# Clearing the PSUM window banks of the edge aggregation: per-step PE zero matmuls replaced by a ScalarE zero write after the copy-out

A Trainium2 kernel in raw Bass, reviewed for correctness before it was run.

## The reference

~~~python
import numpy as np
import jax
import jax.numpy as jnp
def _softmax(x, axis=-1):
    return jax.nn.softmax(x, axis=axis)
def _gelu(x):
    return jax.nn.gelu(x, approximate=True)
def _silu(x):
    return jax.nn.silu(x)
def _sigmoid(x):
    return jax.nn.sigmoid(x)
def _layernorm(x, axis=-1, eps=1e-05):
    m = jnp.mean(x, axis=axis, keepdims=True)
    v = jnp.var(x, axis=axis, keepdims=True)
    return (x - m) / jnp.sqrt(v + eps)
def _scatter_add(tgt, idx, src, axis=0):
    return tgt.at[idx].add(src)
def _segment_sum(src, seg, n):
    return jax.ops.segment_sum(src, seg, n)
kernel_name = 'mk_gps_d1_gnn_r8_f2d083'
def setup_inputs(seed: int=0):
    np.random.seed(seed)
    _w = jnp.asarray
    def _rec_inputs():
        import jax
        import jax.numpy as jnp
        _gk = jax.random.key(seed)
        x = -0.0003713 + 1 * jax.random.normal(jax.random.fold_in(_gk, 1), (6250, 256), jnp.float32)
        src = jax.random.randint(jax.random.fold_in(_gk, 2), (100000,), 0, 6250, jnp.int32)
        dst = jnp.minimum((6250 * jax.random.uniform(jax.random.fold_in(_gk, 3), (100000,)) ** 2.0).astype(jnp.int32), 49999)
        _o = jnp.argsort(dst, stable=True)
        src = src[_o]
        dst = dst[_o]
        edge_type_4 = jax.random.randint(jax.random.fold_in(_gk, 12), (100000,), 0, 4, jnp.int32)
        return (x, src, dst, edge_type_4)
    x, src, dst, edge_type_4 = _rec_inputs()
    def _L0_gnn_setup():
        import jax, jax.numpy as jnp
        import numpy as np
        N = 6250
        E = 100000
        IN = 256
        H = 4
        C = 64
        NUM_EDGE_TYPES = 4
        key = jax.random.key(seed)
        ks = jax.random.split(key, 12)
        s = 1.0 / np.sqrt(IN)
        return {'x': jax.random.normal(ks[0], (N, IN), jnp.float32), 'edge_index': jax.random.randint(ks[1], (2, E), 0, N, jnp.int64), 'edge_type_ids': jax.random.randint(ks[2], (E,), 0, NUM_EDGE_TYPES, jnp.int64), 'edge_emb': jax.random.normal(ks[3], (NUM_EDGE_TYPES, IN), jnp.float32), 'Wq': jax.random.uniform(ks[4], (IN, H * C), jnp.float32, -s, s), 'bq': jnp.zeros((H * C,), jnp.float32), 'Wk': jax.random.uniform(ks[5], (IN, H * C), jnp.float32, -s, s), 'bk': jnp.zeros((H * C,), jnp.float32), 'Wv': jax.random.uniform(ks[6], (IN, H * C), jnp.float32, -s, s), 'bv': jnp.zeros((H * C,), jnp.float32), 'Ws': jax.random.uniform(ks[7], (IN, H * C), jnp.float32, -s, s), 'bs': jnp.zeros((H * C,), jnp.float32)}
    _L0_gnn_all = _L0_gnn_setup()
    _L0_gnn_in = {k: v for k, v in _L0_gnn_all.items() if k in ('edge_emb', 'Wq', 'bq', 'Wk', 'bk', 'Wv', 'bv', 'Ws', 'bs')}
    del _L0_gnn_all
    def _L0_mix_setup():
        import jax, jax.numpy as jnp
        import numpy as np
        DIM = 256
        HEADS = 4
        HEAD_DIM = DIM // HEADS
        MLP_HIDDEN = DIM * 3
        B, N = (8, 512)
        EPS = 1e-05
        def _layernorm(x, g, b):
            mu = jnp.mean(x, axis=-1, keepdims=True)
            var = jnp.mean(jnp.square(x - mu), axis=-1, keepdims=True)
            return (x - mu) * jax.lax.rsqrt(var + EPS) * g + b
        key = jax.random.key(seed)
        ks = jax.random.split(key, 8)
        s = 0.02
        return {'x': jax.random.normal(ks[0], (B, N, DIM), dtype=jnp.float32), 'w_qkv': jax.random.normal(ks[1], (DIM, 3 * DIM), dtype=jnp.float32) * s, 'b_qkv': jnp.zeros((3 * DIM,), dtype=jnp.float32), 'norm_g': jnp.ones((DIM,), dtype=jnp.float32), 'norm_b': jnp.zeros((DIM,), dtype=jnp.float32), 'w_fc1': jax.random.normal(ks[2], (DIM, MLP_HIDDEN), dtype=jnp.float32) * s, 'b_fc1': jnp.zeros((MLP_HIDDEN,), dtype=jnp.float32), 'w_fc2': jax.random.normal(ks[3], (MLP_HIDDEN, DIM), dtype=jnp.float32) * s, 'b_fc2': jnp.zeros((DIM,), dtype=jnp.float32)}
    _L0_mix_all = _L0_mix_setup()
    _L0_mix_in = {k: v for k, v in _L0_mix_all.items() if k in ('w_qkv', 'b_qkv', 'norm_g', 'norm_b', 'w_fc1', 'b_fc1', 'w_fc2', 'b_fc2')}
    del _L0_mix_all
    def _L0_ffn_setup():
        import jax, jax.numpy as jnp
        import numpy as np
        BN_EPS = 0.001
        def _bn(h, g, b, m, v):
            return g * (h - m) * jax.lax.rsqrt(v + BN_EPS) + b
        key = jax.random.key(seed)
        ks = jax.random.split(key, 8)
        B, F, Df = (256, 64, 256)
        E, H, D = (8, 256, 256)
        s1 = 1.0 / np.sqrt(Df)
        s2 = 1.0 / np.sqrt(H)
        return {'x': jax.random.normal(ks[0], (B, F, Df), jnp.float32), 'Wr': jax.random.normal(ks[1], (Df, E), jnp.float32) * s1, 'br': jnp.zeros((E,), jnp.float32), 'W1': jax.random.normal(ks[2], (E, Df, H), jnp.float32) * s1, 'b1': jnp.zeros((E, H), jnp.float32), 'g1': jnp.ones((E, H), jnp.float32), 'be1': jnp.zeros((E, H), jnp.float32), 'm1': jnp.zeros((E, H), jnp.float32), 'v1': jnp.ones((E, H), jnp.float32), 'W2': jax.random.normal(ks[3], (E, H, H), jnp.float32) * s2, 'b2': jnp.zeros((E, H), jnp.float32), 'g2': jnp.ones((E, H), jnp.float32), 'be2': jnp.zeros((E, H), jnp.float32), 'm2': jnp.zeros((E, H), jnp.float32), 'v2': jnp.ones((E, H), jnp.float32), 'Wo': jax.random.normal(ks[4], (E, H, D), jnp.float32) * s2, 'bo': jnp.zeros((E, D), jnp.float32)}
    _L0_ffn_all = _L0_ffn_setup()
    _L0_ffn_in = {k: v for k, v in _L0_ffn_all.items() if k in ('Wr', 'br', 'W1', 'b1', 'g1', 'be1', 'm1', 'v1', 'W2', 'b2', 'g2', 'be2', 'm2', 'v2', 'Wo', 'bo')}
    del _L0_ffn_all
    return {'x': x, 'src': src, 'dst': dst, 'edge_type_4': edge_type_4, 'L0_gnn_edge_emb': _L0_gnn_in['edge_emb'], 'L0_gnn_Wq': _L0_gnn_in['Wq'], 'L0_gnn_bq': _L0_gnn_in['bq'], 'L0_gnn_Wk': _L0_gnn_in['Wk'], 'L0_gnn_bk': _L0_gnn_in['bk'], 'L0_gnn_Wv': _L0_gnn_in['Wv'], 'L0_gnn_bv': _L0_gnn_in['bv'], 'L0_gnn_Ws': _L0_gnn_in['Ws'], 'L0_gnn_bs': _L0_gnn_in['bs'], 'L0_mix_w_qkv': _L0_mix_in['w_qkv'], 'L0_mix_b_qkv': _L0_mix_in['b_qkv'], 'L0_mix_norm_g': _L0_mix_in['norm_g'], 'L0_mix_norm_b': _L0_mix_in['norm_b'], 'L0_mix_w_fc1': _L0_mix_in['w_fc1'], 'L0_mix_b_fc1': _L0_mix_in['b_fc1'], 'L0_mix_w_fc2': _L0_mix_in['w_fc2'], 'L0_mix_b_fc2': _L0_mix_in['b_fc2'], 'L0_ffn_Wr': _L0_ffn_in['Wr'], 'L0_ffn_br': _L0_ffn_in['br'], 'L0_ffn_W1': _L0_ffn_in['W1'], 'L0_ffn_b1': _L0_ffn_in['b1'], 'L0_ffn_g1': _L0_ffn_in['g1'], 'L0_ffn_be1': _L0_ffn_in['be1'], 'L0_ffn_m1': _L0_ffn_in['m1'], 'L0_ffn_v1': _L0_ffn_in['v1'], 'L0_ffn_W2': _L0_ffn_in['W2'], 'L0_ffn_b2': _L0_ffn_in['b2'], 'L0_ffn_g2': _L0_ffn_in['g2'], 'L0_ffn_be2': _L0_ffn_in['be2'], 'L0_ffn_m2': _L0_ffn_in['m2'], 'L0_ffn_v2': _L0_ffn_in['v2'], 'L0_ffn_Wo': _L0_ffn_in['Wo'], 'L0_ffn_bo': _L0_ffn_in['bo']}
def reference(x, src, dst, edge_type_4, L0_gnn_edge_emb, L0_gnn_Wq, L0_gnn_bq, L0_gnn_Wk, L0_gnn_bk, L0_gnn_Wv, L0_gnn_bv, L0_gnn_Ws, L0_gnn_bs, L0_mix_w_qkv, L0_mix_b_qkv, L0_mix_norm_g, L0_mix_norm_b, L0_mix_w_fc1, L0_mix_b_fc1, L0_mix_w_fc2, L0_mix_b_fc2, L0_ffn_Wr, L0_ffn_br, L0_ffn_W1, L0_ffn_b1, L0_ffn_g1, L0_ffn_be1, L0_ffn_m1, L0_ffn_v1, L0_ffn_W2, L0_ffn_b2, L0_ffn_g2, L0_ffn_be2, L0_ffn_m2, L0_ffn_v2, L0_ffn_Wo, L0_ffn_bo):
    import jax
    import jax.numpy as jnp
    def _L0_gnn_ref(x, edge_index, edge_type_ids, edge_emb, Wq, bq, Wk, bk, Wv, bv, Ws, bs):
        import jax, jax.numpy as jnp
        import numpy as np
        N = 6250
        E = 100000
        IN = 256
        H = 4
        C = 64
        NUM_EDGE_TYPES = 4
        src, dst = (edge_index[0], edge_index[1])
        ef = edge_emb[edge_type_ids]
        esum = jax.ops.segment_sum(ef, src, num_segments=N)
        cnt = jax.ops.segment_sum(jnp.ones((ef.shape[0], 1), ef.dtype), src, num_segments=N)
        x = x + esum / jnp.maximum(cnt, 1.0)
        q = (x @ Wq + bq).reshape(N, H, C)
        k = (x @ Wk + bk).reshape(N, H, C)
        v = (x @ Wv + bv).reshape(N, H, C)
        alpha = jnp.sum(q[dst] * k[src], axis=-1) / jnp.sqrt(jnp.float32(C))
        amax = jax.ops.segment_max(alpha, dst, num_segments=N)
        amax = jnp.where(jnp.isfinite(amax), amax, 0.0)
        a = jnp.exp(alpha - amax[dst])
        denom = jax.ops.segment_sum(a, dst, num_segments=N) + 1e-16
        wv = jax.ops.segment_sum(a[:, :, None] * v[src], dst, num_segments=N)
        out = wv / denom[:, :, None]
        return out.reshape(N, H * C) + (x @ Ws + bs)
    def _L0_mix_ref(x, w_qkv, b_qkv, norm_g, norm_b, w_fc1, b_fc1, w_fc2, b_fc2):
        import jax, jax.numpy as jnp
        import numpy as np
        DIM = 256
        HEADS = 4
        HEAD_DIM = DIM // HEADS
        MLP_HIDDEN = DIM * 3
        B, N = (8, 512)
        EPS = 1e-05
        def _layernorm(x, g, b):
            mu = jnp.mean(x, axis=-1, keepdims=True)
            var = jnp.mean(jnp.square(x - mu), axis=-1, keepdims=True)
            return (x - mu) * jax.lax.rsqrt(var + EPS) * g + b
        Bx, Nx, C = x.shape
        scale = HEAD_DIM ** (-0.5)
        qkv = (x @ w_qkv + b_qkv).reshape(Bx, Nx, 3, HEADS, HEAD_DIM)
        qkv = jnp.transpose(qkv, (2, 0, 3, 1, 4))
        q, k, v = (qkv[0], qkv[1], qkv[2])
        k = k * scale
        attn = jnp.einsum('bhnd,bhne->bhde', k, v)
        attn = jax.nn.softmax(attn, axis=-1)
        xf = jnp.einsum('bhde,bhne->bhnd', attn, q)
        xf = jnp.transpose(xf, (0, 2, 1, 3)).reshape(Bx, Nx, C)
        x = x + xf
        h = _layernorm(x, norm_g, norm_b)
        h = jax.nn.gelu(h @ w_fc1 + b_fc1, approximate=False) @ w_fc2 + b_fc2
        return x + h
    def _L0_ffn_ref(x, Wr, br, W1, b1, g1, be1, m1, v1, W2, b2, g2, be2, m2, v2, Wo, bo):
        import jax, jax.numpy as jnp
        import numpy as np
        BN_EPS = 0.001
        def _bn(h, g, b, m, v):
            return g * (h - m) * jax.lax.rsqrt(v + BN_EPS) + b
        feat = jnp.mean(x, axis=0)
        w = jax.nn.softmax(feat @ Wr + br, axis=-1)
        h = jnp.einsum('bfd,edh->bfeh', x, W1) + b1
        h = jax.nn.relu(_bn(h, g1, be1, m1, v1))
        h = jnp.einsum('bfeh,ehk->bfek', h, W2) + b2
        h = jax.nn.relu(_bn(h, g2, be2, m2, v2))
        y = jnp.einsum('bfeh,ehd->bfed', h, Wo) + bo
        return jnp.einsum('bfed,fe->bfd', y, w)
    edge_index = jnp.stack([src, dst])
    xn = _layernorm(x, axis=-1)
    x = x + _L0_gnn_ref(xn, edge_index, edge_type_4, L0_gnn_edge_emb, L0_gnn_Wq, L0_gnn_bq, L0_gnn_Wk, L0_gnn_bk, L0_gnn_Wv, L0_gnn_bv, L0_gnn_Ws, L0_gnn_bs) + _L0_mix_ref(xn[None], L0_mix_w_qkv, L0_mix_b_qkv, L0_mix_norm_g, L0_mix_norm_b, L0_mix_w_fc1, L0_mix_b_fc1, L0_mix_w_fc2, L0_mix_b_fc2)[0]
    x = x + _L0_ffn_ref(_layernorm(x, axis=-1)[None], L0_ffn_Wr, L0_ffn_br, L0_ffn_W1, L0_ffn_b1, L0_ffn_g1, L0_ffn_be1, L0_ffn_m1, L0_ffn_v1, L0_ffn_W2, L0_ffn_b2, L0_ffn_g2, L0_ffn_be2, L0_ffn_m2, L0_ffn_v2, L0_ffn_Wo, L0_ffn_bo)[0]
    return x
_drawn_inputs = setup_inputs
def setup_inputs(seed=0):
    import zlib
    import numpy as np
    out = dict(_drawn_inputs(seed))
    spreads = {'L0_gnn_bq': (0.0, 0.8),
     'L0_gnn_bk': (0.0, 0.8),
     'L0_gnn_bv': (0.0, 0.1),
     'L0_gnn_bs': (0.0, 0.1),
     'L0_mix_b_qkv': (0.0, 0.1),
     'L0_mix_norm_g': (1.0, 0.6),
     'L0_mix_norm_b': (0.0, 0.8),
     'L0_mix_b_fc1': (0.0, 0.593),
     'L0_mix_b_fc2': (0.0, 0.1),
     'L0_ffn_br': (0.0, 0.504),
     'L0_ffn_b1': (0.0, 0.678),
     'L0_ffn_g1': (1.0, 0.6),
     'L0_ffn_be1': (0.0, 0.688),
     'L0_ffn_m1': (0.0, 0.67),
     'L0_ffn_v1': (1.0, 0.6),
     'L0_ffn_b2': (0.0, 0.486),
     'L0_ffn_g2': (1.0, 0.6),
     'L0_ffn_be2': (0.0, 0.509),
     'L0_ffn_m2': (0.0, 0.497),
     'L0_ffn_v2': (1.0, 0.6),
     'L0_ffn_bo': (0.0, 0.36)}
    factors = {}
    for name, (base, spread) in spreads.items():
        noise = np.random.default_rng([zlib.crc32(name.encode()), seed]).standard_normal(out[name].shape)
        drawn = base * np.exp(spread * noise) if base else spread * noise
        out[name] = jnp.asarray(drawn.astype(out[name].dtype))
    for name, factor in factors.items():
        out[name] = (out[name] * factor).astype(out[name].dtype)
    return out
~~~

## The kernel before

This version passed the check below.

Parts that the change does not touch are left out, as marked.

~~~python
from contextlib import ExitStack
import concourse.bass as bass
from concourse import mybir
ALU = mybir.AluOpType
ACT = mybir.ActivationFunctionType
AX_X = mybir.AxisListType.X
F32 = mybir.dt.float32
BF16 = mybir.dt.bfloat16
F32R = mybir.dt.float32r
I32 = mybir.dt.int32
U32 = mybir.dt.uint32
P = 128
BIG_NEG = -1.0e30
FAR = 1 << 20
def ds(start, size):
    return bass.ds(start, size)
def gps_layer_kernel(nc, x, src, dst, etype, edge_emb, Wq, bq, Wk, bk, Wv, bv, Ws, bs,
                     w_qkv, b_qkv, norm_g, norm_b, w_fc1, b_fc1, w_fc2, b_fc2,
                     Wr, br, W1, b1, g1, be1, m1, v1, W2, b2, g2, be2, m2, v2, Wo, bo, out):
    N, D = x.shape
    E = src.shape[0]
    NTYPE = edge_emb.shape[0]
    H, C = 4, 64
    NW = -(-N // P)
    TAIL = N - (NW - 1) * P
    ET = -(-E // P)
    G = 8
    NS = -(-(ET + NW) // G) * G
    NB = -(-NS // P)
    NSP = NB * P
    NGR = NS // G
    AC = D + H
    HT = -(-ET // (2 * G)) * 2 * G
    NK = NW * NTYPE
    EPS = 1e-5
    MH = w_fc1.shape[1]
    NE = W1.shape[0]
    FE = E // P
    FB = FE // P
    FR = FE - FB * P
    EREST = E - FE * P
    TG = 2
    T4 = 4
    FGROUPS = [3] + [T4] * ((NW - 9) // T4) + [3, 3]
    NFG = len(FGROUPS)
    FSTART = [sum(FGROUPS[:g]) for g in range(NFG)]
    assert sum(FGROUPS) == NW
    WT = T4 * D
    NG = (NW - 1) // TG
    NM = MH // P
    QT = 4
    QW = QT * P
    NQ = -(-NW // QT)
    NF = D // P
    HG = G // 2
    NHF = 2 * NGR
    PIECES = 8
    NPOS = NW + HG
    X0 = NPOS * AC - NW * D
    SL = 2 * D + H
    KP = 16
    KEYS = 5
    KVS = 6
    CELLS = 21
    LOT = (CELLS + 1) * AC
    CH = 8
    CS = CH * HG
    NCH = NHF // CH
    LAG = CH + 3
    WL = H * (CS + 1)
    SHIFT = 3
    U = 2 * KP
    TURNS = NHF // U
    LAST = NHF + LAG + 1
    assert NW % 7 == 0 and NW == NG * TG + 1 and NE == 8 and NHF % CH == 0 and KP % CH == 0 and U % PIECES == 0
    assert TURNS * U // PIECES == NG and (NG + 1) * PIECES + SHIFT < NHF and CS * H <= P
    HI = HT // (2 * G)
    HA, HB, HI1, HI3, HX = 5, 11, 15, 18, 24
    assert HI1 < HI3 < HX < HI and G == 8
    CREDIT = 2
    ORDER_GAPS, ORDER_FLAG, SLOT_KEYS, SLOT_COLS, SLOT_ROW, X_VAR, X_SHIFT, GRAM_ZERO = range(1, 9)
# ... lines 82 to 94 left out
    srcS = nc.dram_tensor("edges_src", [(ET + 1) * P], I32, kind="Internal").ap()
    dstS = nc.dram_tensor("edges_dst", [(ET + 1) * P], I32, kind="Internal").ap()
    srcT = nc.dram_tensor("sorted_src", [ET * P], I32, kind="Internal").ap()
    dstT = nc.dram_tensor("sorted_dst", [ET * P], I32, kind="Internal").ap()
    nextD = nc.dram_tensor("next_place", [NW * P], F32, kind="Internal").ap()
    downD = nc.dram_tensor("descents", [P], F32, kind="Internal").ap()
    relD = nc.dram_tensor("rel_rows", [NSP, P], BF16, kind="Internal").ap()
    xnD = nc.dram_tensor("xn_rows", [NW * P, D], F32, kind="Internal").ap()
    kvD = nc.dram_tensor("kv_rows", [NW * P, 2 * D], F32, kind="Internal").ap()
    sxD = nc.dram_tensor("sx_rows", [NW * P, D], F32, kind="Internal").ap()
    penD = nc.dram_tensor("pen_rows", [NSP, P + 1], F32, kind="Internal").ap()
    idxD = nc.dram_tensor("src_cols", [P, NSP], U32, kind="Internal").ap()
    tabD = nc.dram_tensor("chain_rows", [3, NSP], F32, kind="Internal").ap()
    resD = nc.dram_tensor("res_rows", [NW * P, D], F32, kind="Internal").ap()
# ... lines 109 to 112 left out
    with ExitStack() as ctx:
        def sb(name, shape, dt):
            return ctx.enter_context(nc.sbuf_tensor(name, shape, dt))
        sems = {}
        def sem(name):
            if name not in sems:
                sems[name] = ctx.enter_context(nc.semaphore(name))
# ... lines 120 to 135 left out
        WE = NE * NF * D
        stage = ExitStack()
        def held(name, shape, dt):
            return stage.enter_context(nc.sbuf_tensor(name, shape, dt))
# ... lines 140 to 147 left out
        RN, WN, AN, PRE = 16 * NSP + 8, 9280, 7168, 24768
        early = ExitStack()
        def pre(name, shape, dt):
            return early.enter_context(nc.sbuf_tensor(name, shape, dt))
# ... lines 152 to 172 left out
        def part(name, shape, dt):
            return parts.enter_context(nc.sbuf_tensor(name, shape, dt))
# ... lines 175 to 189 left out
        def mid(name, shape, dt):
            return late.enter_context(nc.sbuf_tensor(name, shape, dt))
# ... lines 192 to 216 left out
        HELD = 2 * NSP + NHF + 2 * (NCH + 4)
        sb("gap4", [P, HELD - 2 * WT], F32)
        raw = ExitStack()
        e_raw01 = raw.enter_context(nc.sbuf_tensor("e_raw01", [P, 2 * WE], F32))
        raw.enter_context(nc.sbuf_tensor("gap7", [P, 2 * WE], F32))
        e_raw2 = raw.enter_context(nc.sbuf_tensor("e_raw2", [P, WE], F32))
# ... lines 223 to 234 left out
        FREE = HG * LOT + 2 * HG * P + AC // 2 + H + 3 * (WL + 2)
# ... lines 236 to 239 left out
        ps = ctx.enter_context(nc.psum_tensor("ps", [P, 8 * 512], F32))
# ... lines 241 to 281 left out
        OC = next(c for c in range(1000, 1, -1) if (E - 1) % c == 0)
        OR = (E - 1) // OC
# ... lines 284 to 329 left out
        ATT = {4 * r - 2: r for r in range(1, 9)}
        ATT_BD, ATT_EXP = 21, 5
# ... lines 332 to 340 left out
        PS_AL = bank(0, AC, AC + P)
        PS_END = [bank(b, AC, AC + CS * H)[0:1, :] for b in (1, 3)]
        PS_ENDS = ps[0:1, 512:512 * 5].rearrange("p (a x) -> p a x", a=2)[:, :, AC:AC + CS * H]
        PS_CAR = bank(0, AC + P, AC + P + 2)
        PS_OPEN = bank(0, AC + P + 4, AC + P + 4 + H)
        PS_EX = bank(2, AC, AC + CS * H)
# ... lines 347 to 383 left out
        def _(sp):
# ... lines 385 to 476 left out
            def tab_load(k):
                for a in range(3):
                    sp.dma_start(tab[:, WE2 * a + 1:WE2 * a + 1 + WL].rearrange("p (h s) -> p h s", h=H)[:, :, 0:CS],
                                 tabD[a:a + 1, ds(k * CS, CS)].unsqueeze(1).broadcast_to([1, H, CS])).then_inc(sem("tab_in"), 16)
            def tiles(t, g, n):
                return t[ds(g * (TG * P), n * P), :].rearrange("(t p) d -> p t d", p=P)
# ... lines 483 to 569 left out
        def _(pool):
# ... lines 571 to 699 left out
            settled(pool.tensor_scalar(marks[:, NHF:NHF + NCH], marks[:, NHF:NHF + NCH], -1.0, None, ALU.add))
            settled(pool.tensor_tensor(endF[:, 0:NS].rearrange("p (i g) -> p i g", g=HG), wr, base_f.unsqueeze(2).broadcast_to([1, NHF, HG]), ALU.subtract))
            settled(pool.tensor_copy(slot_w[:, 0:NS], endF[:, 0:NS]))
            pool.sem_inc(sem("marks_made"), 1)
# ... lines 704 to 706 left out
            def gather(i, c, m):
# ... lines 708 to 713 left out
                if i == 2:
                    pool.memset(zeros[:, :], 0.0).then_inc(sem("pass_zero"), 1)
                    pool.memset(tab[:, :], BIG_NEG).then_inc(sem("pass_zero"), 1)
                pool.sem_inc(sem("begun"), 1)
# ... lines 718 to 724 left out
        def _(act):
            act.wait_ge(sem("ident"), 2)
            act.activation(pick, ident[:, :], ACT.Copy).then_inc(sem("steps_in"), 1)
            act.wait_ge(sem("hist_keys"), 1)
            act.activation(lo_rows, lo_f, ACT.Copy).then_inc(sem("steps_in"), 1)
            for c in range(2 * HI3):
                act.wait_ge(sem("hist_ps"), reuse(c, 2))
# ... lines 732 to 743 left out
            act.wait_ge(sem("early_ps"), 7)
            act.activation(endF, ps[0:1, 0:NSP], ACT.Copy).then_inc(sem("ends_sb"), 1)
            act.activation(endL, ps[0:1, 1024:1024 + NSP], ACT.Copy).then_inc(sem("ends_sb"), 1)
            act.wait_ge(sem("hist_ps"), done(2 * HI3 - 1))
            act.activation(stepped, bank(4, 0, NK), ACT.Copy).then_inc(sem("ends_sb"), 1)
            act.sem_inc(sem("xs_in"), CREDIT)
            act.wait_ge(sem("w_in"), 224)
            act.activation(w_up, w_gnn, ACT.Copy).then_inc(sem("w_upper"), 1)
            def take_x(t, k):
                act.wait_ge(sem("gram_ps"), reuse(t, 2))
                act.activation(xs[k][:, 0:D], xnode(t), ACT.Copy).then_inc(sem("xs_in"), 1)
            with act.Fori(0, NW // 2) as it:
                for k in range(2):
# ... lines 757 to 760 left out
            def turned(b):
                n = min(QT, NW - b * QT) * P
                act.wait_ge(sem("r4T_ps"), b + 1)
                if b >= 2:
                    act.wait_ge(sem("xE_ps"), b - 1)
                act.activation(r4T[b % 2][:, 0:n], bank(2, 0, n)[0:3 * NTYPE, :], ACT.Copy).then_inc(sem("r4T_sb"), 1)
            def upper(b):
                n = min(QT, NW - b * QT) * P
# ... lines 769 to 771 left out
                for i in range(NF):
                    last = act.activation(xU[b % 2][:, i * QW:i * QW + n], bank(i, 0, n), ACT.Copy)
                last.then_inc(sem("xT_up"), 1)
            turned(0)
# ... lines 776 to 786 left out
            def mix_turned(g, n):
                act.wait_ge(sem("m_T_ps"), g + 1)
                act.activation(halves(m_T[:, :], n), halves(bank(6), n), ACT.Copy).then_inc(sem("m_T_sb"), 1)
            def mix(g, p, n, nxt):
                if p == 0:
# ... lines 792 to 797 left out
                                             bias=m_col[:, NF + i:NF + i + 1], scale=m_col[:, i:i + 1])
                    ins.then_inc(sem("m_hT_sb"), 1)
                if p in FC1:
                    for f in FC1[p]:
                        act.wait_ge(sem("fc1_ps"), g * (NM // 2) + (p - 2))
                        act.activation(m_gT[:, f * TG * P:f * TG * P + n * P], bank(6, f % 2 * TG * P, f % 2 * TG * P + n * P), ACT.Gelu,
                                       bias=m_col[:, 2 * NF + f:2 * NF + f + 1]).then_inc(sem("gelu"), 1)
                if p == 7 and nxt:
                    mix_turned(g + 1, nxt)
            def sum_keys(j):
                key = keys[j % 2]
                for g in range(HG):
                    ins = act.activation(key[:, g * P:(g + 1) * P], iota_f[:, :], ACT.Abs, bias=relC[:, ds(j * HG + g, 1)], scale=-1.0)
                ins.then_inc(sem("far_made"), 1)
                act.wait_ge(sem("far_made"), j + 1)
                act.activation(key[:, :], key[:, :], ACT.Relu, bias=1.0, scale=-1.0).then_inc(sem("sum_keys"), 1)
            def spread_weights(k):
                lots = ring[:, :].rearrange("p (g c a) -> p c g a", g=HG, a=AC)
                ex = PS_EX.rearrange("p (h n g) -> p n g h", h=H, g=HG)
                first = 0
                for u in range(1, CH + 1):
                    if u == CH or cell(k * CH + u) < cell(k * CH + u - 1):
                        at = cell(k * CH + first) + 1
                        ins = act.activation(lots[:, at:at + 4 * (u - first - 1) + 1:4, :, D - H:D], ex[:, first:u], ACT.Copy)
                        first = u
                ins.then_inc(sem("a_made"), 1)
            def new_windows(j):
                _, base = nc.values_load_multi_w_load_instructions(base_w[0:1, ds(j, 1)], engines=(act.engine,), min_val=0, max_val=NW - 1)
                act.wait_ge(sem("agg_ps"), j + 1)
                act.activation(nodes[:, ds(base[0] * AC + AC, (HG - 1) * AC)].rearrange("p (s a) -> p s a", s=HG - 1),
                               ps[:, 512:2048].rearrange("p (s a) -> p s a", s=HG - 1)[:, :, 0:AC], ACT.Copy).then_inc(sem("acc_copied"), 1)
            def step(i, c, m):
                known = isinstance(i, int)
                if not known or 0 <= i - LAG < NHF:
                    sum_keys(i - LAG)
                if c % CH == 3 and (not known or i >= LAG and i - LAG < NHF):
                    kk = m * (U // CH) + (c - LAG) // CH
                    act.wait_ge(sem("ex_T"), kk + 1)
                    if not known or i > LAG:
                        act.wait_ge(sem("agg_ps"), i - LAG)
                    spread_weights(kk)
                if not known or i >= LAG + 1:
                    new_windows(i - (LAG + 1))
                if c % CH == 2 and (not known or i >= CH + 2 and i - (CH + 2) < NHF):
                    kk = m * (U // CH) + (c - (CH + 2)) // CH
                    act.wait_ge(sem("open_diff"), kk + 1)
                    act.activation(open_m[:, 0:H], open_m[:, 0:H], ACT.Exp).then_inc(sem("open_ex"), 1)
                    act.wait_ge(sem("diff_made"), kk + 1)
                    act.activation(segD[:, :], segD[:, :], ACT.Exp).then_inc(sem("ex_made"), 1)
                g, p = dense(c, m)
                if not known or 0 <= g < NG:
                    mix(g, p, TG, 1 if known and g == NG - 1 else TG)
                elif g == NG:
                    mix(g, p, 1, 0)
            act.wait_ge(sem("acc_zero"), 1)
            mix_turned(0, TG)
            for i in range(LAST):
                step(i, i % U, i // U)
            for q in ("f_std", "f_T_sb", "f_exp", "f_wT_sb", "h1_sb", "h2_sb", "h1_up"):
                act.sem_inc(sem(q), CREDIT)
            act.wait_ge(sem("acc_made"), NHF)
# ... lines 859 to 862 left out
            def first_part(g, b, n, q):
# ... lines 864 to 866 left out
                if q == 3:
                    act.wait_ge(sem("f_T_ps"), done(g))
                    for i in range(NF):
                        o = slice(i * QW, i * QW + n * P)
                        act.activation(f_T[b][0][:, o], bank(6 + i, 0, n * P), ACT.Copy)
                        ins = act.activation(f_zT[:, o], bank(6 + i, 0, n * P), ACT.Copy)
                    ins.then_inc(sem("f_T_sb"), 1)
                if q == 5:
                    act.wait_ge(sem("f_sub"), done(g))
                    act.activation(f_lg[:, 0:n * NE], f_lg[:, 0:n * NE], ACT.Exp).then_inc(sem("f_exp"), 1)
                if q == 6:
                    act.wait_ge(sem("f_wT_ps"), done(g))
                    act.activation(f_wT3[:, 0:n * P], bank(6, 0, n * P)[0:3 * NE, :], ACT.Copy).then_inc(sem("f_wT_sb"), 1)
            def layer(l, u, e, n):
                s_ps, s_sb, s_lo = (("l1_ps", "h1_sb", "h1_lo"), ("l2_ps", "h2_sb", "h2_lo"))[l]
# ... lines 882 to 887 left out
                if l == 0:
                    act.wait_ge(sem(s_sb), done(u))
                    act.wait_ge(sem("l2_ps"), reuse(u, 1))
                    act.activation(spread(f_h[l][0], n), spread(f_whole[l], n), ACT.Copy).then_inc(sem("h1_up"), 1)
            def experts(g, b, n, nxt):
                for e in range(NE):
                    u = g * NE + e
                    if e + 2 < NE or nxt:
                        layer(0, u + 2, (e + 2) % NE, n if e + 2 < NE else nxt)
                    if e + 1 < NE or nxt:
                        layer(1, u + 1, (e + 1) % NE, n if e + 1 < NE else nxt)
                    if nxt:
                        first_part(g + 1, 1 - b, nxt, e)
            def upper(l):
                act.wait_ge(sem(f"layer_in{l}"), 16)
                act.activation(e_upper[l], e_w[l], ACT.Copy).then_inc(sem("e_upper"), 1)
            F0 = FGROUPS[0]
            upper(0)
# ... lines 906 to 916 left out
            for g, n in enumerate(FGROUPS):
                experts(g, g % 2, n, FGROUPS[g + 1] if g + 1 < NFG else 0)
        @block.tensor
        def _(pe):
# ... lines 921 to 931 left out
            pe.wait_ge(sem("hist_keys"), 2)
            pe.matmul(bank(4, 0, 256 + NK), loh[0][:, 0:P], koh[0][:, 0:256 + NK], start=True, stop=False, skip_group_check=True)
            pe.matmul(bank(4, 0, 256 + NK), loh[0][:, 0:P], koh[0][:, 0:256 + NK], start=False, stop=False, skip_group_check=True).then_inc(sem("early_ps"), 1)
            def steps_of(c):
                lo = lo_rows[:, c // 16 * P:(c // 16 + 1) * P]
                for h in range(2):
# ... lines 938 to 940 left out
                    if c % 16 == 0:
                        pe.matmul(bank(6 + h), ones_b, fall.unsqueeze(1).broadcast_to([1, G // 2, P]), start=True, stop=False, skip_group_check=True)
                    which = swap if c % 16 else pick
                    pe.matmul(bank(6 + h), lo, which[:, q:q + G // 2].unsqueeze(2).broadcast_to([P, G // 2, P]), start=False, stop=False,
                              skip_group_check=True).then_inc(sem("steps_ps"), 1)
            def tally(c, b):
                pe.wait_ge(sem("oneh"), done(c))
                if c < 2 * HI3:
                    pe.wait_ge(sem("steps_made"), 2 * c + 2)
                at = 0 if c < 2 * HI3 else 256
                for g in range(G):
                    last = pe.matmul(bank(4, at, at + NK), loh[b][:, g * P:(g + 1) * P], koh[b][:, g * NK:(g + 1) * NK], start=False, stop=False, skip_group_check=True)
                last.then_inc(sem("hist_ps"), 1)
            def gram(t, k):
                pe.wait_ge(sem("xs_in"), done(t))
                for i in range(2):
                    last = pe.matmul(bank(6 + i, 0, D + 1), xs[k][:, i * P:(i + 1) * P], xs[k], start=False, stop=False, skip_group_check=True)
                last.then_inc(sem("gram_ps"), 1)
            pe.wait_ge(sem("steps_in"), 4)
# ... lines 960 to 979 left out
            for i, e in ((0, 0), (1, P - 1)):
                for b in range(NB):
                    last = pe.matmul(ps[0:1, 1024 * i + b * P:1024 * i + (b + 1) * P], keyR[:, b * P + e:b * P + e + 1], ident[:, :], start=True, stop=True)
            last.then_inc(sem("early_ps"), 1)
            pe.wait_ge(sem("prep_made"), GRAM_ZERO)
# ... lines 985 to 1007 left out
            def turn_x(b):
# ... lines 1009 to 1011 left out
                for i in range(NF):
                    for t in range(n):
                        pe.matmul(bank(i, t * P, (t + 1) * P), xnode(b * QT + t)[:, i * P:(i + 1) * P], ident[:, :],
                                  start=(t == 0), stop=False, is_transpose=True, skip_group_check=True)
                pe.wait_ge(sem("r4T_sb"), b + 1)
                for i in range(NF):
                    last = pe.matmul(bank(i, 0, n * P), emb3[:, i * P:(i + 1) * P], r4T[b % 2][:, 0:n * P], start=False, stop=True, skip_group_check=True)
                last.then_inc(sem("xE_ps"), 1)
            def project(t, k):
# ... lines 1021 to 1030 left out
            def attend(r):
# ... lines 1032 to 1038 left out
                if r == 2:
                    for i in range(2):
                        for j in range(2):
                            pe.matmul(at(i * D, D), g_G[:, j, i * P:(i + 1) * P], w_mix[:, j, 2 * D:3 * D], start=(j == 0), stop=False)
                        last = pe.matmul(at(i * D, D), g_s[:, i * P:(i + 1) * P], b_mix[0:1, 2 * D:3 * D], start=False, stop=True)
                if r == 3:
                    for i in range(2):
                        for a in range(2):
                            pe.matmul(at(i * P, P), w_mix[:, a, D + i * P:D + (i + 1) * P], g_U[:, a, i * P:(i + 1) * P], start=(a == 0), stop=False)
                        last = pe.matmul(at(i * P, P), b_mix[0:1, D + i * P:D + (i + 1) * P], g_t[:, i * P:(i + 1) * P], start=False, stop=True)
                if r == 4:
                    for a in range(2):
# ... lines 1051 to 1094 left out
            def mix(g, p, n, nxt):
# ... lines 1096 to 1113 left out
                        pe.wait_ge(sem("gelu"), g * NM + 2 * (p - 3))
                    for f in FC1[p]:
                        for i in range(NF):
                            last = pe.matmul(bank(6, f % 2 * TG * P, f % 2 * TG * P + n * P), w_f1[:, i, f * P:(f + 1) * P], m_T[:, i * TG * P:i * TG * P + n * P], start=(i == 0), stop=(i == 1))
                    last.then_inc(sem("fc1_ps"), 1)
                if p in FC2:
                    pe.wait_ge(sem("gelu"), g * NM + (FC2[p][-1] + 1))
                    pe.wait_ge(sem("m_var"), g + 1)
                    for t in range(n):
                        for f in FC2[p]:
                            last = pe.matmul(bank(7, t * D, (t + 1) * D), m_gT[:, f * TG * P + t * P:f * TG * P + (t + 1) * P], w_f2[:, f, :],
                                             start=(f == 0 and t == 0), stop=(f == NM - 1), skip_group_check=True)
                    if p == 7:
                        last.then_inc(sem("fc2_ps"), 1)
                if p == 7 and nxt:
                    mix_turn(g + 1, nxt)
            IN_RANGE = "the table was held to the range where it was made"
            def windows_of(i):
                return nc.values_load_multi_w_load_instructions(wrow[0:1, ds(i * HG, HG)], engines=(pe.engine,), min_val=0, max_val=NW - 1,
                                                                skip_runtime_bounds_check_because=IN_RANGE)[1]
            def places_of(j):
                return nc.values_load_multi_w_load_instructions(slot_w[0:1, ds(j * HG + 1, HG - 1)], engines=(pe.engine,), min_val=0, max_val=HG - 1,
                                                                skip_runtime_bounds_check_because=IN_RANGE)[1]
            def spread_q(i, c, win):
                pe.wait_ge(sem("ohT_made"), i + 1)
                if not isinstance(i, int) or i >= 1:
                    pe.wait_ge(sem("prod_made"), i)
                for g in range(HG):
                    last = pe.matmul(ps[:, 2048 + D * g:2048 + D * (g + 1)], ohT[c % 2][:, g * P:(g + 1) * P], nodes[:, ds(win[g] * AC + HG * AC, D)], start=True, stop=True)
                last.then_inc(sem("qg_ps"), 1)
            def gather_up(j, place, width):
                for g in range(1, HG):
                    pe.matmul(bank(g, 0, width), zeros[:, 0:P], zeros[:, 0:width], start=True, stop=False, skip_group_check=True)
                pe.wait_ge(sem("sum_keys"), j + 1)
                pe.wait_ge(sem("oh2_made"), j + 1)
                for g in range(HG):
                    to = ps[:, ds(place[g - 1] * 512, AC)] if g else bank(0, 0, AC)
                    last = pe.matmul(to, keys[j % 2][:, g * P:(g + 1) * P], kvh(j)[:, g, D:SL], start=(g == 0), stop=False, skip_group_check=True)
                last.then_inc(sem("agg_ps"), 1)
            def step(i, c, m):
                known = isinstance(i, int)
                k = lambda d: m * (U // CH) + (c - d) // CH
                g, p = dense(c, m)
                if not known or 0 <= g < NG:
                    mix(g, p, TG, 1 if known and g == NG - 1 else TG)
                elif g == NG:
                    mix(g, p, 1, 0)
                place = places_of(i - LAG) if not known or 0 <= i - LAG < NHF else None
                win = windows_of(i + 2) if not known or i + 2 < NHF else None
                if not known or i > LAG:
                    pe.wait_ge(sem("acc_made"), i - LAG)
                    pe.wait_ge(sem("acc_copied"), i - LAG)
                if known and i == LAG:
                    pe.wait_ge(sem("a_made"), 1)
                    pe.wait_ge(sem("pass_zero"), 1)
                if c % CH == 3 and (not known or 0 <= i - LAG < NHF):
                    pe.wait_ge(sem("open_f"), k(LAG) + 1)
                if c % CH == CH - 1 and (not known or i < NHF):
                    pe.wait_ge(sem("alpha_made"), i + 1)
                    if not known or i >= CH:
                        pe.wait_ge(sem("diff_made"), k(0))
                    pe.sem_inc(sem("begun"), 1)
                    pe.transpose(PS_AL[0:CS * H, :], alpha[c // CH % 2][:, :], ident[:, :]).then_inc(sem("al_T"), 1)
                if c % CH == 0 and (not known or i >= CH and i - CH < NHF):
                    pe.wait_ge(sem("seg_max"), k(CH) + 1)
                    pe.sem_inc(sem("begun"), 1)
                    pe.matmul(PS_END[0], segF[:, P - 1:P], ident[0:CS * H, 0:CS * H], start=True, stop=True)
                    pe.matmul(PS_END[1], segB[:, 0:1], ident[0:CS * H, 0:CS * H], start=True, stop=True).then_inc(sem("ends_T"), 1)
                if c % CH == 1 and (not known or i >= CH + 1 and i - (CH + 1) < NHF):
                    pe.wait_ge(sem("carry_made"), k(CH + 1) + 1)
                    pe.sem_inc(sem("begun"), 1)
                    for a in range(2):
                        last = pe.matmul(PS_CAR[0:CS * H, a:a + 1], carry[:, a * CS * H:(a + 1) * CS * H], ones_row[:, 0:1], start=True, stop=True)
                    last.then_inc(sem("carry_T"), 1)
                if c % CH == 2 and (not known or i >= CH + 2 and i - (CH + 2) < NHF):
                    pe.wait_ge(sem("open_ex"), k(CH + 2) + 1)
                    pe.wait_ge(sem("ex_made"), k(CH + 2) + 1)
                    pe.sem_inc(sem("begun"), 1)
                    pe.matmul(PS_OPEN, ones_row[:, :], open_m[:, 0:H], start=True, stop=True).then_inc(sem("open_T"), 1)
                    pe.transpose(PS_EX, segD[:, :], ident[0:CS * H, 0:CS * H]).then_inc(sem("ex_T"), 1)
                if not known or 0 <= i - LAG < NHF:
                    gather_up(i - LAG, place, AC if known and i == LAG else 4)
                if win:
                    spread_q(i + 2, c + 2, win)
            spread_q(0, 0, windows_of(0))
            mix_turn(0, TG)
            spread_q(1, 1, windows_of(1))
            for i in range(LAST):
                step(i, i % U, i // U)
            pe.wait_ge(sem("exp_in"), 240)
            pe.wait_ge(sem("acc_made"), NHF)
            pe.wait_ge(sem("acc_copied"), NHF)
            for l in range(2):
                last = pe.transpose(bank(2, l * 80, (l + 1) * 80), e_prow[l][0:80, :], ident[0:80, 0:80])
            last.then_inc(sem("par_turn"), 1)
            def first_part(g, b, n, q):
                if q == 3:
                    pe.wait_ge(sem("f_z_made"), done(g))
                    pe.wait_ge(sem("y_init"), reuse(g, 1))
                    for t in range(n):
                        for i in range(NF):
                            last = pe.transpose(bank(6 + i, t * P, (t + 1) * P), f_z[:, t * D + i * P:t * D + (i + 1) * P], ident[:, :])
                    last.then_inc(sem("f_T_ps"), 1)
                if q == 4:
                    pe.wait_ge(sem("f_T_sb"), done(g))
                    for t in range(n):
                        for i in range(NF):
                            last = pe.matmul(bank(7, t * NE, (t + 1) * NE), f_zT[:, i * QW + t * P:i * QW + (t + 1) * P], e_wr[:, i, :], start=(i == 0), stop=(i == 1))
                    last.then_inc(sem("lg_ps"), 1)
                if q == 6:
                    pe.wait_ge(sem("f_w_made"), done(g))
                    for t in range(n):
                        last = pe.transpose(bank(6, t * P, (t + 1) * P)[0:3 * NE, :], f_w3[:, t * 3 * NE:(t + 1) * 3 * NE].bitcast(F32), ident[:, :])
                    last.then_inc(sem("f_wT_ps"), 1)
                if q == 7:
                    pe.wait_ge(sem("f_wT_sb"), done(g))
                    pe.wait_ge(sem("e_ready"), 3)
                    for t in range(n):
                        last = pe.matmul(ps[:, 6 * 512 + t * D:6 * 512 + (t + 1) * D], f_wT3[:, t * P:(t + 1) * P], e_bo3[:, :], start=True, stop=True)
                    last.then_inc(sem("bo_ps"), 1)
            PASSES = ((0, 0), (0, 1), (1, 0))
# ... lines 1235 to 1247 left out
            def last_layer(u, e, n):
                pe.wait_ge(sem("h2_lo"), done(u))
                pe.wait_ge(sem("y_made"), reuse(u, 1))
                for t in range(n):
                    for i in range(NF):
                        for w, a in PASSES:
                            last = pe.matmul(ps[:, 4 * 512 + t * D:4 * 512 + (t + 1) * D], f_h[1][a][:, i * QW + t * P:i * QW + (t + 1) * P],
                                             e_parts[2][w][:, e, i, :], start=(i == 0 and w + a == 0), stop=(i == NF - 1 and w == 1))
                last.then_inc(sem("l3_ps"), 1)
            def experts(g, b, n, nxt):
                for e in range(NE):
# ... lines 1259 to 1263 left out
                    if e + 1 < NE or nxt:
                        layer(1, u + 1, (e + 1) % NE, b, g, n if e + 1 < NE else nxt)
                    last_layer(u, e, n)
                    if nxt:
# ... lines 1268 to 1279 left out
            for g, n in enumerate(FGROUPS):
                experts(g, g % 2, n, FGROUPS[g + 1] if g + 1 < NFG else 0)
        @block.vector
        def _(dve):
# ... lines 1284 to 1305 left out
            dve.wait_ge(sem("early_ps"), 1)
            dve.tensor_copy(twice(loC), ps[:, 4 * 512:4 * 512 + HT].unsqueeze(2).broadcast_to([P, HT, 2]))
            dve.wait_ge(sem("early_ps"), 2)
            link(dve.tensor_copy(twice(keyC), ps[:, 6 * 512:6 * 512 + HT].unsqueeze(2).broadcast_to([P, HT, 2])))
            dve.wait_ge(sem("iotas"), 7)
            link(dve.tensor_copy(iota_b, iota8_i.rearrange("p (n g) -> p n g", g=G)[:, :, 0]))
# ... lines 1312 to 1323 left out
            def one_hot_keys(c, b):
                dve.wait_ge(sem("hist_ps"), reuse(c, 2))
                for o, k, n in ((loh[b], loC, P), (koh[b], keyC, NK)):
                    if o is loh[b] and c < 2 * HI3:
                        continue
                    ins = dve.tensor_tensor(o[:, 0:G * n].rearrange("p (g m r) -> p g m r", g=G, r=2),
                                            twice(k[:, ds(c * 2 * G, 2 * G)]).unsqueeze(2).broadcast_to([P, G, n // 2, 2]),
                                            iota_b[:, 0:n].rearrange("p (m r) -> p m r", r=2).unsqueeze(1).broadcast_to([P, G, n // 2, 2]), ALU.is_equal)
                ins.then_inc(sem("oneh"), 1)
            def histogram(first, n):
# ... lines 1334 to 1389 left out
            dve.wait_ge(sem("early_ps"), 6)
            dve.tensor_copy(srcC[:, :], ps[:, 1024:1024 + NSP]).then_inc(sem("tables_made"), 1)
            dve.wait_ge(sem("tables_made"), 2)
            dve.tensor_copy(relB, relR[:, :]).then_inc(sem("tables_made"), 1)
# ... lines 1394 to 1552 left out
            def products(i, c, m):
# ... lines 1554 to 1556 left out
                k = kvh(i)[:, :, 0:D]
                dve.tensor_tensor(k, k, ps[:, 2048:3072].rearrange("p (g d) -> p g d", g=HG), ALU.mult).then_inc(sem("prod_made"), 1)
            def scores(i, c, k):
                dve.wait_ge(sem("prod_made"), i + 1)
# ... lines 1561 to 1572 left out
            def carries(k, go):
                X, Y = links_row[:, 0:WL], links_row[:, WE2:WE2 + WL + 1]
# ... lines 1575 to 1577 left out
                if k >= 1:
                    dve.wait_ge(sem("acc_copied"), k * CH + (CH + 1) - LAG)
                go(dve.tensor_copy(links_row[:, :].rearrange("p (a x) -> p a x", a=2)[:, :, 1:1 + H * (CS + 1)].rearrange("p a (h s) -> p a h s", h=H)[:, :, :, 0:CS],
                                   PS_ENDS.rearrange("p a (h s) -> p a h s", h=H)))
# ... lines 1582 to 1602 left out
            def weigh(j):
                kv = kvh(j)
                v4 = kv[:, :, D:2 * D].rearrange("p g (h c) -> p g h c", h=H)
                dve.tensor_tensor(v4, v4, kv[:, :, 2 * D:SL].unsqueeze(3).broadcast_to([P, HG, H, C]), ALU.mult).then_inc(sem("oh2_made"), 1)
            def add_up(j, cj, go):
                _, base = nc.values_load_multi_w_load_instructions(base_w[0:1, ds(j, 1)], engines=(dve.engine,), min_val=0, max_val=NW - 1)
                dve.wait_ge(sem("agg_ps"), j + 1)
                if not isinstance(j, int) or j >= 1:
                    dve.wait_ge(sem("acc_copied"), j)
                acc = nodes[:, ds(base[0] * AC, AC)]
                if cj % CH == 0:
# ... lines 1614 to 1657 left out
            dve.wait_ge(sem("acc_made"), NHF)
            dve.wait_ge(sem("acc_copied"), NHF)
            dve.wait_ge(sem("par_turn"), 1)
            for l in range(2):
# ... lines 1662 to 1673 left out
            def first_part(g, b, n, q, go):
# ... lines 1675 to 1706 left out
                if q == 4:
                    dve.wait_ge(sem("lg_ps"), done(g))
                    go(dve.tensor_tensor(l3, bank(7, 0, n * NE).rearrange("p (t e) -> p t e", e=NE), e_br.unsqueeze(1).broadcast_to([P, n, NE]), ALU.add))
                    go(dve.tensor_reduce(f_m[:, 0:n], l3, AX_X, ALU.max))
                    dve.tensor_tensor(l3, l3, f_m[:, 0:n].unsqueeze(2).broadcast_to([P, n, NE]), ALU.subtract).then_inc(sem("f_sub"), 1)
                if q == 5:
                    dve.wait_ge(sem("f_exp"), done(g))
# ... lines 1714 to 1720 left out
                if q == 7:
                    dve.wait_ge(sem("bo_ps"), done(g))
                    dve.tensor_tensor(y, ps[:, 6 * 512:6 * 512 + n * D].rearrange("p (t d) -> p t d", d=D), y, ALU.add).then_inc(sem("y_init"), 1)
            def lower(l, u, e, n):
                up, lo = [spread(t, n) for t in f_h[l]]
# ... lines 1726 to 1783 left out
_INS = ['x', 'src', 'dst', 'edge_type_4', 'L0_gnn_edge_emb', 'L0_gnn_Wq', 'L0_gnn_bq', 'L0_gnn_Wk', 'L0_gnn_bk', 'L0_gnn_Wv',
# ... lines 1785 to 1788 left out
_OUTS = [((6250, 256), 'float32')]
def kernel(**inputs):
# ... lines 1791 to 1796 left out
    for name in _INS:
        a = _np.ascontiguousarray(inputs[name])
        arrays[f"in_{name}_dram"] = a
        args.append(nc.dram_tensor(f"in_{name}_dram", a.shape, _mybir.dt.from_np(a.dtype), kind="ExternalInput").ap())
    for i, (shape, dtype) in enumerate(_OUTS):
        dt = _mybir.dt.from_np(_np.dtype(dtype))
        args.append(nc.dram_tensor(f"out_{i}_dram", shape, dt, kind="ExternalOutput").ap())
# ... lines 1804 to 1808 left out
~~~

## The change

Each half-step of the edge pass sums its slots into banks 0 to 3 and copies banks 1 to 3 into `nodes`. Until now the tensor engine reopened banks 1 to 3 with a small zero matmul before every sum. Now it does so only for the first half-step, and ScalarE writes zeros over the three banks right after copying them out. Every later sum then accumulates onto zeros, which takes three matmuls per half-step off the tensor engine.

~~~diff
--- before.py
+++ after.py
@@ -824,9 +824,11 @@
             def new_windows(j):
                 _, base = nc.values_load_multi_w_load_instructions(base_w[0:1, ds(j, 1)], engines=(act.engine,), min_val=0, max_val=NW - 1)
                 act.wait_ge(sem("agg_ps"), j + 1)
                 act.activation(nodes[:, ds(base[0] * AC + AC, (HG - 1) * AC)].rearrange("p (s a) -> p s a", s=HG - 1),
-                               ps[:, 512:2048].rearrange("p (s a) -> p s a", s=HG - 1)[:, :, 0:AC], ACT.Copy).then_inc(sem("acc_copied"), 1)
+                               ps[:, 512:2048].rearrange("p (s a) -> p s a", s=HG - 1)[:, :, 0:AC], ACT.Copy)
+                act.activation(ps[:, 512:2048].rearrange("p (s a) -> p s a", s=HG - 1)[:, :, 0:AC],
+                               zeros[:, :].unsqueeze(1).broadcast_to([P, HG - 1, AC]), ACT.Copy).then_inc(sem("acc_copied"), 1)
             def step(i, c, m):
                 known = isinstance(i, int)
                 if not known or 0 <= i - LAG < NHF:
                     sum_keys(i - LAG)
@@ -1140,11 +1142,12 @@
                     pe.wait_ge(sem("prod_made"), i)
                 for g in range(HG):
                     last = pe.matmul(ps[:, 2048 + D * g:2048 + D * (g + 1)], ohT[c % 2][:, g * P:(g + 1) * P], nodes[:, ds(win[g] * AC + HG * AC, D)], start=True, stop=True)
                 last.then_inc(sem("qg_ps"), 1)
-            def gather_up(j, place, width):
-                for g in range(1, HG):
-                    pe.matmul(bank(g, 0, width), zeros[:, 0:P], zeros[:, 0:width], start=True, stop=False, skip_group_check=True)
+            def gather_up(j, place):
+                if j == 0:
+                    for g in range(1, HG):
+                        pe.matmul(bank(g, 0, AC), zeros[:, 0:P], zeros[:, 0:AC], start=True, stop=False, skip_group_check=True)
                 pe.wait_ge(sem("sum_keys"), j + 1)
                 pe.wait_ge(sem("oh2_made"), j + 1)
                 for g in range(HG):
                     to = ps[:, ds(place[g - 1] * 512, AC)] if g else bank(0, 0, AC)
@@ -1191,9 +1194,9 @@
                     pe.sem_inc(sem("begun"), 1)
                     pe.matmul(PS_OPEN, ones_row[:, :], open_m[:, 0:H], start=True, stop=True).then_inc(sem("open_T"), 1)
                     pe.transpose(PS_EX, segD[:, :], ident[0:CS * H, 0:CS * H]).then_inc(sem("ex_T"), 1)
                 if not known or 0 <= i - LAG < NHF:
-                    gather_up(i - LAG, place, AC if known and i == LAG else 4)
+                    gather_up(i - LAG, place)
                 if win:
                     spread_q(i + 2, c + 2, win)
             spread_q(0, 0, windows_of(0))
             mix_turn(0, TG)
~~~

## The check

The check is the build for the chip, then a run in the instruction-level simulator with its race detector on. The run must end, and the outputs must be finite and agree with the reference within bounds. The ways it can end:

A. it passes
B. a data race: two accesses to the same memory (SBUF, PSUM or DRAM) that nothing orders, a PSUM bank conflict among them
C. a semaphore race: a wait that different increments can meet, or an increment or clear that is not ordered with a wait and can change what the wait sees
D. deadlock or hang: instructions wait on each other for ever, whether the build finds the cycle, the simulator stops, or the run times out
E. NaN or inf turns up in an output or on the way
F. wrong values: finite, but they differ from the reference by more than the check allows
G. a read of memory that was never written or still holds another tile's data, or an access out of bounds
H. the build refuses the kernel: no space, an operand or instruction that the hardware rules do not allow, or a check of the builder such as low-precision accumulation
I. the chip stops the program with an error

## The review, before the run

**Written bits.** Only `j == 0` now clears banks 1..3 for the sums, with `start=True` over all AC = 260 columns. Every later sum into them is `start=False`.

Other matmuls still clear bits there. `PS_END` hits banks 1 and 3 at `c % CH == 0`, and the `PS_EX` transpose hits bank 2 at `c % CH == 2`. Bits in columns 0:AC are therefore set in some quadrants and clear in others.

The Trainium skill's PSUM page says a matmul without `first_mm` adds where the bit is set and overwrites where it is clear, and that zero is the one safe engine-written seed. The seed here is zero. The clearing matmuls stand before `gather_up` in the step, and its four sums are consecutive, so no partial sum loses its bit midway. Bank 0 keeps `start=(g == 0)`.

**PE against the zero write.** `new_windows(j)` waits for `agg_ps >= j + 1`. PE step i waits for `acc_copied >= i - LAG` before any write to banks 0..3, so `gather_up(j)` starts after `new_windows(j-1)`. The increment now sits on the second activation and covers both; `last.then_inc(sem("xT_up"), 1)` already relies on in-order ScalarE completion. The count stays one per j, and no wait was added, so there is no new cycle.

**DVE against the zero write.** `carries(k)` reads `PS_ENDS` in banks 1 and 3. It waits for `acc_copied >= k*CH + CH + 1 - LAG`. PE fills those cells at step i = (k+1)*CH, so this is `new_windows(i-LAG)`, zero write included. For k = 1, i = 16 and the wait is for 6, which is j = 5. The next zero write needs `gather_up` of step i+1, which follows PE's wait for `carry_made`. For k = 0, i = 8 is below LAG = 11, so no zero write exists yet.

**PS_EX.** ScalarE reads bank 2 columns from AC upward in `spread_weights`, earlier in its own stream. The zero write touches only 0:AC. PE step i+1 cannot write until `acc_copied` follows.

**Same-engine reuse.** The second activation overwrites what the first reads, with no semaphore between them. This is write-after-read on an in-order engine. `sum_keys` guards a read-after-write, which is a different hazard. A detector that flagged write-after-read here would report a race, but in-order reads make that unlikely.

**The `zeros` operand.** `zeros[:, 0:AC]` was already legal, and `AC // 2` in `FREE` fits a bf16 [P, AC] tile, so the broadcast to [P, 3, AC] matches the output. ScalarE does not wait for `pass_zero`, but PE does at `i == LAG` before the first `agg_ps`, so the order is transitive. The fp32 output over three banks is allowed: the PSUM page permits 4-byte ScalarE writes, and the SBUF page reports later steps of a 2 KiB row landing in the next bank.

**Values.** A bank with no slot in a step formerly gave stale numbers for windows not yet reached; it now gives zeros. Those positions are overwritten when the window is reached. At j = 0 all 260 columns are written, so the first copy reads nothing uninitialised.

**End of the pass: least trust.** The last reader of `zeros` is now ScalarE in `new_windows(NHF-1)`; it was PE before `agg_ps` reached NHF. `acc_made >= NHF` does not cover it, because `add_up(NHF-1)` waits only for `acc_copied >= NHF - 1`. PE and DVE wait for `acc_copied >= NHF`. A DMA that reused those bytes after `acc_made` alone would race. The raw expert weights span 5*4096 = 20480 words, and the ring alone takes 22880. If ring and raw share a base and `zeros` follows the ring, the raw loads miss it. The allocation lines are not shown.

Chances: A 75%, B 15%, C 1%, D 1%, E 1%, F 4%, G 1%, H 2%, I 0%.

Forecast: A

## The result

The version failed with a data race.

~~~text
RaceCondition: Single-core race (core 0)
WRITE(ps) without proper synchronization with prior op READ(ps) which is Activation instruction #245, but this WRITE is only synchronized with Activation instructions through #243.
Prior Instruction I-5395 : ACT Activation out=[dt.float32@nodes_set:R[Activation_tmp_5393][[13780, 128], [1, 780]]] in=[dt.float32@ps_set+512:[[4096, 128], [512, 3], [1, 260]], 0, 1, 0] func=ActivationFunctionType.Copy 
Current Instruction I-5396 : ACT Activation out=[dt.float32@ps_set+512:[[4096, 128], [512, 3], [1, 260]]] in=[dt.bfloat16@zeros_set:[[260, 128], [0, 3], [1, 260]], 0, 1, 0] func=ActivationFunctionType.Copy  update:S[acc_copied]++1
~~~

## The repair

A later version passed the same check. Against the failing version:

~~~diff
--- before.py
+++ after.py
@@ -819,19 +819,20 @@
                     if u == CH or cell(k * CH + u) < cell(k * CH + u - 1):
                         at = cell(k * CH + first) + 1
                         ins = act.activation(lots[:, at:at + 4 * (u - first - 1) + 1:4, :, D - H:D], ex[:, first:u], ACT.Copy)
                         first = u
                 ins.then_inc(sem("a_made"), 1)
             def new_windows(j):
                 _, base = nc.values_load_multi_w_load_instructions(base_w[0:1, ds(j, 1)], engines=(act.engine,), min_val=0, max_val=NW - 1)
                 act.wait_ge(sem("agg_ps"), j + 1)
                 act.activation(nodes[:, ds(base[0] * AC + AC, (HG - 1) * AC)].rearrange("p (s a) -> p s a", s=HG - 1),
-                               ps[:, 512:2048].rearrange("p (s a) -> p s a", s=HG - 1)[:, :, 0:AC], ACT.Copy)
+                               ps[:, 512:2048].rearrange("p (s a) -> p s a", s=HG - 1)[:, :, 0:AC], ACT.Copy).then_inc(sem("sums_read"), 1)
+                act.wait_ge(sem("sums_read"), j + 1)
                 act.activation(ps[:, 512:2048].rearrange("p (s a) -> p s a", s=HG - 1)[:, :, 0:AC],
                                zeros[:, :].unsqueeze(1).broadcast_to([P, HG - 1, AC]), ACT.Copy).then_inc(sem("acc_copied"), 1)
             def step(i, c, m):
                 known = isinstance(i, int)
                 if not known or 0 <= i - LAG < NHF:
                     sum_keys(i - LAG)
                 if c % CH == 3 and (not known or i >= LAG and i - LAG < NHF):
                     kk = m * (U // CH) + (c - LAG) // CH
                     act.wait_ge(sem("ex_T"), kk + 1)
~~~

## Why

**The fault.** Two neighbouring ScalarE instructions in `new_windows` use the same PSUM bytes, and no semaphore stands between them. The first ends in `ps[:, 512:2048].rearrange("p (s a) -> p s a", s=HG - 1)[:, :, 0:AC], ACT.Copy)`. It reads columns 0 to 259 of banks 1, 2 and 3 into `nodes`. The second writes zeros over exactly those columns.

The message names this pair. I-5395 has the input `ps_set+512:[[4096, 128], [512, 3], [1, 260]]`. I-5396 has the same pattern as its output, reads `zeros_set` and carries `acc_copied`.

**Where the order was lost.** Before the change ScalarE only read these banks here, and the tensor engine reset them inside `gather_up`. That reset stood behind `pe.wait_ge(sem("acc_copied"), i - LAG)`, and the copy itself raised `acc_copied`. A semaphore therefore ordered the read before the next write.

The change moved the reset to ScalarE and moved `then_inc(sem("acc_copied"), 1)` from the copy to the zero write. Nothing then announced the end of the copy to the instruction behind it. The message shows that the tool did not take issue order on ScalarE as proof that the earlier read was over.

**The numbers in the message.** The write is synchronised "through #243" and the read is #245. This fits the code of a step that runs neither `spread_weights` nor the `open_m` block. The first call of `new_windows` is at i = LAG + 1 = 12, where c % CH = 4, and both are skipped.

In that step `sum_keys` issues four Abs activations. ScalarE waits for the last one with `act.wait_ge(sem("far_made"), j + 1)`. The Relu follows, and then the copy. Counted that way, the last Abs is #243, the Relu #244 and the copy #245. The message does not name the trip, so this is a fit and not a proof. The same pair is unordered at every j.

**The repair.** It has two parts. `.then_inc(sem("sums_read"), 1)` on the copy raises a semaphore when the read is complete. `act.wait_ge(sem("sums_read"), j + 1)` holds the zero write until then.

The counts agree. `new_windows` runs once for each j from 0 to NHF - 1, so after the copy of trip j the semaphore stands at j + 1. The copy precedes the wait in ScalarE's own stream and needs nothing that comes after the wait, so the pair cannot block itself.

The wait adds a real order and does not merely quiet the detector. The write now starts after the read has ended. `acc_copied` still follows both instructions.

**What has nothing to do with it.** The repair touches nothing else. The `if j == 0` in `gather_up`, the accumulation onto ScalarE's zeros, the bits cleared by `PS_END` and `PS_EX`, the dropped `width` argument and the later last use of `zeros` all stay as they were in the version that passed.

**Not settled.** What the extra wait costs in time is not shown. Nor is whether the failing version would have given right values with the detector off (not run).

## On a chip

Harm on a chip is not established. The Trainium skill's page "ScalarE: Activation LUTs" says that back-to-back ACTIVATEs overlap by about 93 ns, so the zero write can begin its work before the copy is finished; but the two walk the same columns in the same order, and nothing shown measures whether a later write can overtake an earlier read on this engine. The detector's objection is certain and the damage is open.

## The review in hindsight

The review found the very pair and then let it go: "This is write-after-read on an in-order engine. `sum_keys` guards a read-after-write, which is a different hazard." It went on: "A detector that flagged write-after-read here would report a race, but in-order reads make that unlikely." It took it as likely, and put 15% on a race, that the detector treats issue order on ScalarE as order between a read and a later write. No quoted line supports that.

The review cited `last.then_inc(sem("xT_up"), 1)` for another point, that the increment on the second activation covers both, and that use holds. That line shows that one increment may stand for earlier instructions towards another engine. It says nothing about when the next instruction on the same engine may overwrite an operand still being read.

The diff held the evidence. It removes `then_inc(sem("acc_copied"), 1)` from the copy, so after the change no semaphore marks the end of that read before the zero write. The old overwrite stood behind a wait on that increment, and the new one stands behind no wait that covers the copy. `sum_keys`, which waits on its own `far_made` before touching `key` again, shows that this kernel does not leave a read after a write on one engine to the queue there; it does not settle the case of a write after a read, as the review said, but it was a reason to doubt the queue.

The place given least trust, the reuse of `zeros` at the end of the pass, stayed unchanged in the version that passed.

## What to carry to other kernels

When a change moves an overwrite onto the engine that has just read the buffer, look for a semaphore between the read and the write, even when the two are neighbours in one queue. In this hand-synchronised kernel the race detector counted a write after a read on ScalarE as unordered when no wait covered the read's completion. When an increment moves from one instruction to the next, ask which access has lost its only completion mark.
